# A change to a kernel

A Trainium2 kernel in raw Bass. Each change is traced through the code before it is run; then its result is given, and at the end why.

## The inputs

From the reference program:

~~~python
kernel_name = 'mk_conv_seq_d2_conv_nchw96_r2_7472c2'
~~~

The reference program's inputs, by name, type and shape:

~~~text
x: float32 [8, 48, 96, 96]
L0_conv_w_f: float32 [192, 96, 3, 3]
L0_conv_b_f: float32 [192]
L0_conv_w_b: float32 [192, 96, 3, 3]
L0_conv_b_b: float32 [192]
L0_conv_w_proj: float32 [48, 96]
L0_conv_gamma: float32 [48]
L0_conv_beta: float32 [48]
L1_conv_w_pw1: float32 [288, 48]
L1_conv_bn1_g: float32 [288]
L1_conv_bn1_b: float32 [288]
L1_conv_bn1_m: float32 [288]
L1_conv_bn1_v: float32 [288]
L1_conv_w_dw: float32 [288, 1, 3, 3]
L1_conv_bnd_g: float32 [288]
L1_conv_bnd_b: float32 [288]
L1_conv_bnd_m: float32 [288]
L1_conv_bnd_v: float32 [288]
L1_conv_w_pw2: float32 [48, 288]
L1_conv_bn2_g: float32 [48]
L1_conv_bn2_b: float32 [48]
L1_conv_bn2_m: float32 [48]
L1_conv_bn2_v: float32 [48]
L1_conv_w_mask: float32 [1, 48]
L1_conv_b_mask: float32 [1]
L1_conv_w_sal: float32 [288, 48]
L1_conv_b_sal: float32 [288]
~~~

## The kernel

This version passes the check below. Parts that the changes do not touch are left out, as marked.

~~~python
from contextlib import ExitStack
import numpy as np
import concourse.bass as bass
from concourse import mybir
F32 = mybir.dt.float32
F32R = mybir.dt.float32r
I32 = mybir.dt.int32
BF16 = mybir.dt.bfloat16
ACT = mybir.ActivationFunctionType
ALU = mybir.AluOpType
AX = mybir.AxisListType
B, C, H, W = 8, 48, 96, 96
HB = B // 2
HC = 48
HID = 288
P = 128
LO, HI = 0, 64
PX = H * W
NH = HB * W
WP = W + 2
HG = 96
NG = HID // HG
TOPK = 144
EPS = 1e-5
S1, T1, TAP, SD, TD, W2, NPAR = 0, 1, 2, 11, 12, 13, 64
UNITS = 3
UC = 64
CH = 8
CPX = CH * W
NCH = H // CH
X1_PART = 16 * W
X_PARTS = HB * PX // X1_PART
KEPT = 3
KEPT_PX = 2 * B * W
CONSTS = 3 * P + HG + 2 * UNITS * UC
ROW_B = B
P_IMAGES = (0, 4, 1, 5, 2, 6)
D_UNITS = (ROW_B, 3, 7)
D_IMAGES = D_UNITS[1:]
GROUPS = (0, 1, 3, 2)
W_A = 0
W_B = W_A + HB * P
W_DG = W_B + HB * 32
W_P2 = W_DG + len(P_IMAGES) * 9 * 32
FOLDED = 2 + 64
W_D2 = W_P2 + len(P_IMAGES) * 2 * FOLDED
W_B2 = W_D2 + len(D_IMAGES) * 64
W_PRM = W_B2 + 2 * P
W_PRB = W_PRM + 13 * (B + 1)
W_ZT = W_PRB + 4
WCOLS = W_ZT + 1
H1_PX = (CH + 2) * WP
SHARED = max(2 * KEPT * KEPT_PX, WCOLS + 5 * H1_PX + CPX)
def carved(shared, at, *shape):
    size = 1
    for n in shape:
        size *= n
    flat = shared[:, at:at + size]
    if len(shape) == 1:
        return flat
    if len(shape) == 2:
        return flat.rearrange("p (a b) -> p a b", a=shape[0])
    return flat.rearrange("p (n a b c) -> p n a b c", n=shape[0], a=shape[1], b=shape[2])
def at_least(eng, sem, value):
    if not isinstance(value, int) or value > 0:
        eng.wait_ge(sem, value)
def recurrence(nc, x_steps, w_gates, w_kinds, h_rows, x_lanes, x_parts, x_copied, h_kept, w_proj, wp, wp_loaded):
    STEPS = H
    SETS = 8
    FULL = B * WP
    XC = 16
    XR = C - XC
    KEEP = 40.0
    with ExitStack() as ctx:
        def sb(name, shape, dt=F32):
            return ctx.enter_context(nc.sbuf_tensor(name, shape, dt))
        def sem(name):
            return ctx.enter_context(nc.semaphore(name))
# ... lines 79 to 94 left out
        gates = [[ctx.enter_context(nc.psum_tensor(f"gates{p}{d}", [P, 2, 512], F32)) for d in range(2)] for p in range(2)]
# ... lines 96 to 112 left out
        def halves(p):
            return slice(HB * p, HB * p + HB)
        def lanes(d):
            return slice(HI * d, HI * d + HC)
        block = ctx.enter_context(nc.Block())
        def turns(eng, body):
            body(0, True, False)
            with eng.Fori(1, STEPS // 2 - 1) as i:
                body(i, False, False)
            body(STEPS // 2 - 1, False, True)
        def load_weights(eng, d):
            def src(row, lanes_by, count, tap, taps):
                a = w_gates[row:row + 1, 1 + tap, 2 * d:2 * d + 2, :]
                return bass.AP(tensor=a.tensor, offset=a.offset, ap=[[lanes_by * 28 * P, count]] + taps + [[1, 2 * P]])
# ... lines 127 to 131 left out
            for n in range(2):
                eng.dma_start(w_raw[base + n:base + 32:2, 3:6], src(even, 2, 16, 0, each)).then_inc(w_loaded[d], 16)
                eng.dma_start(w_raw[base + 32 + n:base + 64:2, 3:6], src(last, 1, 16, 0, each)).then_inc(w_loaded[d], 16)
            both = [[4 * P, 2]]
            eng.dma_start(w_raw[base:base + 32, 6], src(even, 2, 16, 0, both)).then_inc(w_loaded[d], 16)
            eng.dma_start(w_raw[base + 32:base + 64, 6], src(last, 1, 16, 0, both)).then_inc(w_loaded[d], 16)
            eng.dma_start(w_raw[base:base + 16, 7], src(even, 2, 16, 2, [])).then_inc(w_loaded[d], 16)
            eng.dma_start(w_raw[base + 16:base + 32, 7], src(last, 1, 16, 2, [])).then_inc(w_loaded[d], 16)
            eng.dma_start(w_raw[base + 32:base + 34, 7], w_gates[96:98, 0, 2 * d:2 * d + 2, :]).then_inc(w_loaded[d], 16)
        @block.sync
        def _(sp):
            def load_raw(t, e):
                for d in range(2):
                    a = x_steps[t, HI * d + XC:HI * d + C]
                    twice = bass.AP(tensor=a.tensor, offset=a.offset, ap=[[B * W, XR], [0, 2], [1, B * W]])
                    sp.dma_start(x_raw[e][HI * d:HI * d + HI].rearrange("p b w -> p (b w)"), twice).then_inc(raw_in[e], 16)
            def load_next(t, e):
                for d in range(2):
                    sp.dma_start(sig_o[e][HI * d + HC:HI * d + HI], x_steps[t, HI * d:HI * d + XC]).then_inc(next_in[e], 16)
            def shift(e):
                high = [x_both[e][HI * d:HI * d + HI:2].bitcast(F32).rearrange("p b w -> p (b w)") for d in range(2)]
                for d, a in enumerate(high):
                    own = x_taps[e][HI * d:HI * d + HI].bitcast(F32).rearrange("p b w -> p (b w)")[:, 0:FULL - 2]
                    two = bass.AP(tensor=a.tensor, offset=a.offset, ap=[a.ap[0], [1, 2], [1, FULL - 2]])
                    sp.dma_start(own, two).then_inc(taps_in[e], 16)
                for d, a in enumerate(high):
                    own = x_last[e][HI * d:HI * d + XR].bitcast(F32).rearrange("p b w -> p (b w)")
                    sp.dma_start(own, a).then_inc(last_in[e], 16)
            def store_h(i, e):
                for d in range(2):
                    two = i if d == 0 else i * -1 + (H // 2 - 1)
                    own = slice(HI * d, HI * d + HI)
                    row = e if d == 0 else 1 - e
                    if isinstance(two, int) and not KEPT <= two < H // 2 - KEPT:
                        to = h_kept[own, two if two < KEPT else two - H // 2 + 2 * KEPT, row]
                    else:
                        to = h_rows[two, own, row]
                    sp.dma_start(to, h_new[e][own]).then_inc(h_stored[e], 16)
            load_raw(0, 0)
            sp.wait_ge(dve_clear, 1)
# ... lines 172 to 217 left out
            def product(p, d, m, w, n, moving, start=False, stop=False):
                own = slice(HI * d, HI * d + HI)
                return nc.tensor.matmul(gates[p][d][:, m, 0:NH], w[own, n, m, :], moving[own], start=start, stop=stop)
# ... lines 221 to 270 left out
            def gate(out, p, d, m, col, func):
                at = slice(HI * d, HI * d + HC)
                return nc.scalar.activation(out[at], gates[p][d][col:col + HC, m, 0:NH].rearrange("p (b w) -> p b w", b=HB), func)
# ... lines 274 to 302 left out
            def cast_x(u, e, loaded):
                dve.wait_ge(raw_in[e], loaded)
                nc.vector.tensor_copy(x_both[e][:, :, 1:1 + W], x_raw[e][:]).then_inc(x_cast, 1)
            def finish_x(u, e):
                dve.wait_ge(x_cast, u + 1)
                nc.vector.scalar_tensor_tensor(x_both[e][:, :, 1:1 + W], x_both[e][:, :, 1:1 + W].bitcast(F32), minus[:, 0:1],
                                               x_raw[e][:], ALU.mult, ALU.add).then_inc(x_ready, 1)
            def split(q, e, p):
                b = halves(p)
                nc.vector.tensor_copy(state[1 - e][:, 0, b, 1:1 + W], h_new[e][:, b]).then_inc(hi_ready, 1)
                dve.wait_ge(hi_ready, q + 3)
                nc.vector.tensor_tensor(state[1 - e][:, 1, b, 1:1 + W], h_new[e][:, b],
                                        state[1 - e][:, 0, b, 1:1 + W].bitcast(F32), ALU.subtract).then_inc(lo_ready, 1)
# ... lines 316 to 400 left out
def projection(nc, h_rows, h_kept, wp, wp_loaded, y, stats):
    ROWS, BUFS = 2, 4
    TURN = ROWS * BUFS
    TURNS = H // TURN
    HERE = 2 * KEPT
    SHORT = -(-HERE // BUFS)
    with ExitStack() as ctx:
        def sem(name):
            return ctx.enter_context(nc.semaphore(name))
        h_in = [ctx.enter_context(nc.sbuf_tensor(f"h_in{n}", [P, ROWS, B, W], F32)) for n in range(BUFS)]
        ps = ctx.enter_context(nc.psum_tensor("proj", [P, TURN, 512], F32))
# ... lines 412 to 414 left out
        def pair_at(i, n):
            if isinstance(i, int) and BUFS * i + n < HERE:
                place = BUFS * i + n
                return place if place < KEPT else place - HERE + H // 2
            return i * BUFS + (n - KEPT)
        def row_at(i, k):
            return pair_at(i, k // ROWS) * ROWS + k % ROWS
        def loads_before(i, n):
            return i - sum(1 for j in range(SHORT) if BUFS * j + n < HERE)
        def turns(eng, body):
            for i in range(SHORT + 1):
                body(i)
            with eng.Fori(SHORT + 1, TURNS) as i:
                body(i)
        @block.sync
        def _(sp):
            def body(i):
                for n in range(BUFS):
                    if isinstance(i, int) and BUFS * i + n < HERE:
                        continue
                    if not isinstance(i, int) or loads_before(i, n):
                        sp.wait_ge(row_summed, TURN * (i - 1) + ROWS * (n + 1))
                    sp.dma_start(h_in[n][:], h_rows[pair_at(i, n)]).then_inc(h_loaded[n], 16)
            turns(sp, body)
# ... lines 439 to 458 left out
        def _(act):
            def body(i):
                for k in range(TURN):
                    act.wait_ge(row_summed, TURN * i + k + 1)
                    nc.scalar.activation(y[:, :, bass.ds(row_at(i, k), 1), :],
                                         ps[:, k, 0:NH].rearrange("p (b r w) -> p b r w", b=HB, r=1),
                                         ACT.Identity).then_inc(row_kept, 1)
            turns(act, body)
        @block.vector
        def _(dve):
            def body(i):
                for k in range(TURN):
                    dve.wait_ge(row_kept, TURN * i + k + 1)
                    nc.vector.bn_stats(stats[:, bass.ds(row_at(i, k) * 6, 6)],
                                       y[:, :, bass.ds(row_at(i, k), 1), :]).then_inc(row_measured, 1)
            turns(dve, body)
            dve.wait_ge(row_measured, H)
def residual(nc, shared, y, stats, consts, norms, x_parts, x_copied, sums, folded, prefetch, w_mask, b_mask, mask_rows, masks_stored,
             cst, ws, bs, par, loaded, place, passes, ident32, half_of):
    PART = X1_PART
    PARTS = X_PARTS
    BUFS = 6
    BLOCK = 512
    BLOCKS = PX // BLOCK
    with ExitStack() as ctx:
        def sb(name, shape, dt=F32):
            return ctx.enter_context(nc.sbuf_tensor(name, shape, dt))
        def sem(name):
            return ctx.enter_context(nc.semaphore(name))
# ... lines 488 to 499 left out
        logits = ctx.enter_context(nc.psum_tensor("logits", [P, 2, BLOCK], F32))
# ... lines 501 to 505 left out
        ident, ones = cst[:, P:2 * P], cst[:, 2 * P:3 * P]
        before = cst[:, 3 * P:3 * P + HG]
# ... lines 508 to 514 left out
        ps_s = ctx.enter_context(nc.psum_tensor("ps_s", [P, NG, B], F32))
        ps_b = [ctx.enter_context(nc.psum_tensor(f"ps_b{n}", [P, 512], F32)) for n in range(2)]
        ps_p = ctx.enter_context(nc.psum_tensor("ps_p", [P, NG, B], F32))
        ps_z = ctx.enter_context(nc.psum_tensor("ps_z", [P, C], F32))
        ps_t = ctx.enter_context(nc.psum_tensor("ps_t", [P, B], F32))
# ... lines 520 to 526 left out
        def load(sp, i):
            sp.dma_start(x_in[i % BUFS][:], x_parts[i]).then_inc(x_loaded[i % BUFS], 16)
        def own(i):
            return y[:, i % HB].rearrange("p r w -> p (r w)")[:, i // HB * PART:(i // HB + 1) * PART]
        @block.sync
        def _(sp):
# ... lines 533 to 538 left out
            for half in range(2):
                lanes = slice(64 * half, 64 * half + 64)
                sp.dma_start(w_one[lanes, 31:32], w_mask[lanes, 64 * half:64 * half + 1],
                             allow_slow_non_contiguous=True).then_inc(mask_loaded, 16)
            sp.dma_start(limit[:, 0:1], b_mask).then_inc(mask_loaded, 16)
            for i in range(2, PARTS):
# ... lines 545 to 553 left out
        def _(dve):
            count = [0]
            def then(ins):
                count[0] += 1
                ins.then_inc(step, 1)
                dve.wait_ge(step, count[0])
# ... lines 560 to 568 left out
            nc.vector.tensor_scalar(ratio[:, 0:1], half_stat[:, 0:1], half_stat[:, 0:1], -1.0, ALU.mult,
                                    ALU.mult).then_inc(side_step, 1)
            dve.wait_ge(side_step, 2)
            then(nc.vector.tensor_tensor(nv[:, 0, 7:8], ratio[:, 0:1], half_stat[:, 1:2], ALU.add))
# ... lines 573 to 579 left out
            then(nc.vector.tensor_tensor(folded[:, 0, :], ratio[:], nv[:, 1, :], ALU.mult))
            nc.vector.tensor_tensor(tmp[:], folded[:, 0, :], nv[:, 3, :], ALU.mult).then_inc(side_step, 1)
            dve.wait_ge(side_step, 3)
            then(nc.vector.tensor_tensor(folded[:, 1, :], nv[:, 2, :], tmp[:], ALU.subtract))
            dve.wait_ge(mask_loaded, 48)
            nc.vector.tensor_scalar(limit[:, 1:2], limit[:, 0:1], -1.0, None, ALU.mult).then_inc(limit_ready, 1)
            for i in range(PARTS):
                dve.wait_ge(relued, i + 1)
# ... lines 588 to 591 left out
            dve.wait_ge(added, PARTS)
            nc.vector.tensor_reduce(sums[:], part_sums[:].rearrange("p (n b) -> p b n", b=HB), AX.X, ALU.add).then_inc(sums_ready, 1)
            def do(ins, wait=True):
                d[0] += 1
                ins.then_inc(dve_did, 1)
                if wait:
                    dve.wait_ge(dve_did, d[0])
            dve.wait_ge(loaded, 80)
            nc.vector.tensor_scalar(scales[:], ident[0:C, 0:C], folded[0:C, 0, 6:7], None, ALU.mult).then_inc(scales_ready, 1)
            for g in range(NG):
                do(nc.vector.tensor_copy(par[:, g, S1:T1 + 1], folded[0:HG, :, g]), False)
# ... lines 603 to 610 left out
                                               ALU.is_gt, ALU.add, accum_out=above[:, g, b:b + 1]), False)
                marks["counted", b] = d[0]
            dve.wait_ge(dve_did, d[0])
            do(nc.vector.tensor_scalar(chosen[:], above[:], float(TOPK), None, ALU.is_lt))
            marks["chosen"] = d[0]
            dve.wait_ge(limit_ready, 1)
            dve.wait_ge(logits_done, 1)
            nc.vector.tensor_scalar(masks, logits[:], limit[:, 1:2], None, ALU.is_ge).then_inc(masks_ready, 1)
            nc.vector.tensor_reduce(ident32[:], ident.rearrange("p (k c) -> p c k", k=4), AX.X, ALU.add)
            nc.vector.tensor_reduce(half_of[:], ident.rearrange("p (i h k) -> p h i k", i=HB, h=2), AX.XY, ALU.add)
            dve.wait_ge(pe_did, marks_pe("places", 0))
            do(nc.vector.scalar_tensor_tensor(place[:], ps_p[0:HG], 1.0, chosen[:], ALU.add, ALU.mult))
            do(nc.vector.tensor_scalar(place[:], place[:], -1.0, None, ALU.add))
            do(nc.vector.tensor_reduce(most[:], ps_t[0:HG], AX.X, ALU.max))
            dve.wait_ge(scales_spread, 1)
            for g in range(NG):
                nc.vector.tensor_tensor(par[:, g, W2:W2 + C], par[:, g, W2:W2 + C], ps_z[0:HG], ALU.mult).then_inc(w2_scaled, 1)
            dve.wait_ge(w2_scaled, NG)
            do(nc.vector.tensor_scalar(passes[0:1, 0:1], most[0:1], float(TOPK), 1.0, ALU.is_gt, ALU.add))
        @block.scalar
        def _(act):
# ... lines 632 to 634 left out
            for i in range(PARTS):
                at = own(i)
                nc.scalar.activation(at, at, ACT.Relu, bias=folded[:, 1, 7:8],
                                     scale=folded[:, 0, 7:8]).then_inc(relued, 1)
            act.wait_ge(pe_did, 1)
            for g in range(NG):
                nc.scalar.activation(sal[:, g, :], ps_s[0:HG, g, :], ACT.Sigmoid, bias=bs[:, g:g + 1],
                                     scale=1.0 / PX).then_inc(act_did, 1)
            act.wait_ge(act_did, NG)
            for b in range(B):
# ... lines 645 to 650 left out
        def _(pe):
            pe.wait_ge(pairing_loaded, 16)
            pe.wait_ge(step, 3)
            nc.tensor.matmul(ps, pairing[:], moments[:], start=True, stop=True).then_inc(averaged, 1)
            pe.wait_ge(mask_loaded, 48)
            def block_of(j, pairs):
                for pair in pairs:
                    for half in range(2):
                        lanes = slice(64 * half, 64 * half + 64)
                        mm = nc.tensor.matmul(logits[32 * pair:32 * pair + 32, half, :], w_one[lanes, 31 - j:63 - j],
                                              y[lanes, pair].rearrange("p r w -> p (r w)")[:, BLOCK * j:BLOCK * (j + 1)],
                                              start=(j == 0), stop=(j == BLOCKS - 1), skip_group_check=True)
                if j == BLOCKS - 1 and pairs[-1] == HB - 1:
                    mm.then_inc(logits_done, 1)
            for j in range(BLOCKS - 3):
                if j % 3 == 0:
# ... lines 667 to 669 left out
            for j in range(BLOCKS - 3, BLOCKS):
                block_of(j, (0, 1))
            def did(mm, name):
                mm.then_inc(pe_did, 1)
                t[0] += 1
                assert t[0] == marks_pe(*name), name
# ... lines 676 to 683 left out
            pe.wait_ge(scales_ready, 1)
            nc.tensor.matmul(ps_z[0:HG, :], ones[0:C, 0:HG], scales[:], start=True, stop=True).then_inc(scales_spread, 1)
            for b in range(B):
                pe.wait_ge(spread_ready, b + 1)
# ... lines 688 to 704 left out
        def _(pool):
            nc.gpsimd.memset(w_one[:], 0.0).then_inc(one_clear, 1)
def marks_pe(what, n):
    if what == "sal":
        return 1
    if what == "spread":
        return 2 + n
    if what == "places":
        return 2 + B
def gather(nc, shared, cst, par, w1, place, folded, packs, packs_stored, passes, ident32, half_of):
    ORDER = [pair + HB * half for pair in range(HB) for half in range(2)]
    FOLD = C + 2
    with ExitStack() as ctx:
        def sb(name, shape, dt=F32):
            return ctx.enter_context(nc.sbuf_tensor(name, shape, dt))
        def sem(name):
            return ctx.enter_context(nc.semaphore(name))
# ... lines 722 to 724 left out
        wt, spare = (carved(shared, n * WCOLS, WCOLS) for n in range(2))
        ps_w = [ctx.enter_context(nc.psum_tensor(f"ps_w{n}", [P, 512], F32)) for n in range(2)]
        ps_q = [ctx.enter_context(nc.psum_tensor(f"ps_q{n}", [P, 512], F32)) for n in range(2)]
        ps_tail = ctx.enter_context(nc.psum_tensor("ps_tail", [P, 512], F32))
# ... lines 729 to 733 left out
        ODD = len(P_IMAGES) // 2
        def odd_before(n):
            return min(max(n, 0) // 2, ODD)
        def tile(q):
            return spare if q else wt
        def repeated(ap, count):
            return bass.AP(tensor=ap.tensor, offset=ap.offset, ap=[ap.ap[0], [0, count]] + list(ap.ap[1:]))
        @block.sync
        def _(sp):
            n = sp.value_load(passes[0:1, 0:1], min_val=1, max_val=2)
            with sp.If(n > 1):
                sp.wait_ge(cleared, 2)
                sp.wait_ge(w1_copied, 2 * HB)
                sp.wait_ge(diagonal, 2 * len(P_IMAGES))
                sp.wait_ge(last_copied, 2)
                sp.wait_ge(folds_copied, 2 * ODD)
                sp.dma_start(packs, spare[:]).then_inc(packs_stored, 16)
                sp.wait_ge(packs_stored, 16)
        @block.gpsimd
        def _(pool):
            def program(q):
                nc.gpsimd.memset(tile(q)[:, W_B:W_B + HB * 32], 0.0)
                nc.gpsimd.memset(tile(q)[:, W_P2:W_PRM], 0.0).then_inc(cleared, 1)
            program(0)
            n = pool.value_load(passes[0:1, 0:1], min_val=1, max_val=2)
            with pool.If(n > 1):
                program(1)
        @block.tensor
        def _(pe):
            def program(q):
                for k, b in enumerate(ORDER):
                    pair, half = b % HB, b // HB
                    if half == 0:
                        pe.wait_ge(onehot_ready, (B + 1) * q + k + 2)
                        at_least(pe, w1_copied, HB * q + pair - 1)
                        for g in range(NG):
                            for h in range(2):
                                mm = nc.tensor.matmul(ps_w[pair % 2][64 * h:64 * h + 64, 0:TOPK], w1[:, g, :],
                                                      onehot[:, g, pair + HB * h, :], start=(g == 0), stop=(g == NG - 1),
                                                      skip_group_check=True)
                        mm.then_inc(w1_gathered, 1)
                    at_least(pe, params_ready, B * q + k - 1)
                    at_least(pe, copied_out, (B - ODD) * q + max(k - 1, 0) - odd_before(k - 1))
                    at_least(pe, folds_copied, ODD * q + odd_before(k - 1))
                    for g in range(NG):
                        for m in range(2):
                            mm = nc.tensor.matmul(ps_q[k % 2][64 * m:64 * m + 64, 0:NPAR], onehot[:, g, b, 64 * m:64 * m + 64],
                                                  par[:, g, :], start=(g == 0), stop=(g == NG - 1), skip_group_check=True)
                    mm.then_inc(gathered, 1)
                at_least(pe, last_copied, q)
                pe.wait_ge(onehot_ready, (B + 1) * (q + 1))
                for turn in range(2):
                    for g in range(NG):
                        for i in range(HB):
                            lane = 32 * ((i + 2 * turn) % HB)
                            mm = nc.tensor.matmul(ps_tail[lane:lane + 32, NPAR * turn:NPAR * (turn + 1)],
                                                  onehot_b[:, g, i, :, :], par[:, g, :],
                                                  start=(g == 0), stop=(g == NG - 1), skip_group_check=True)
                mm.then_inc(tail_gathered, 1)
            n = pe.value_load(passes[0:1, 0:1], min_val=1, max_val=2)
            program(0)
# ... lines 795 to 797 left out
        def _(act):
            def program(q):
                act.wait_ge(cleared, q + 1)
                for pair in range(HB):
# ... lines 802 to 804 left out
                    for half in range(2):
                        own, to = slice(64 * half, 64 * half + 64), W_B + 32 * pair + 16 * half
                        last = nc.scalar.activation(tile(q)[own, to:to + 16], got[own, P:TOPK], ACT.Copy)
                    last.then_inc(w1_copied, 1)
                    if pair < ODD:
                        k = 2 * pair + 1
# ... lines 811 to 823 left out
        def _(dve):
            def program(q):
# ... lines 826 to 841 left out
                for k, b in enumerate(ORDER):
                    dve.wait_ge(gathered, B * q + k + 1)
                    got = ps_q[k % 2]
                    nc.vector.tensor_copy(w[:, W_PRM + 13 * b:W_PRM + 13 * b + 13], got[:, 0:W2]).then_inc(params_ready, 1)
                    if b in P_IMAGES:
                        u = P_IMAGES.index(b)
# ... lines 848 to 858 left out
                        to = W_DG + 32 * 9 * u
                        nc.vector.tensor_tensor(w[:, to:to + 32 * 9].rearrange("p (t k) -> p t k", t=9),
                                                repeated(ident32[:], 9), taps, ALU.mult).then_inc(diagonal, 1)
                    else:
                        u = D_IMAGES.index(b)
                        nc.vector.tensor_copy(w[:, W_D2 + 64 * u:W_D2 + 64 * u + C], got[:, W2:W2 + C]).then_inc(copied_out, 1)
                dve.wait_ge(tail_gathered, q + 1)
                nc.vector.tensor_copy(w[:, W_PRM + 13 * B:W_PRM + 13 * B + 13], ps_tail[:, 0:W2])
                for turn in range(2):
                    for half in range(2):
                        to = W_B2 + P * turn + 64 * half
                        nc.vector.tensor_scalar(w[:, to:to + C], ps_tail[:, NPAR * turn + W2:NPAR * turn + W2 + C],
                                                half_of[:, half:half + 1], None, ALU.mult)
                for x in range(2):
                    for h in range(2):
                        own = slice(64 * h, 64 * h + 64)
                        turn = x ^ h
                        nc.vector.tensor_copy(w[own, W_PRB + 2 * x:W_PRB + 2 * x + 2],
                                              ps_tail[own, NPAR * turn + SD:NPAR * turn + TD + 1])
                if q == 0:
                    nc.vector.tensor_copy(w[:, W_ZT:W_ZT + 1], folded[:, 1, 6:7]).then_inc(last_copied, 1)
                else:
# ... lines 881 to 885 left out
def bottleneck(nc, shared, y, out_lanes, packs, passes, mask_rows, masks_stored):
    NP, ND, NZ = len(P_IMAGES) // 2, len(D_UNITS), len(GROUPS)
    JOBS = 9
    with ExitStack() as ctx:
        def sb(name, shape, dt=F32):
            return ctx.enter_context(nc.sbuf_tensor(name, shape, dt))
        def sem(name):
            return ctx.enter_context(nc.semaphore(name))
        mask = sb("mask", [P, CPX], BF16)
        wt = carved(shared, 0, WCOLS)
        h1 = [carved(shared, WCOLS + H1_PX * n, CH + 2, WP) for n in range(5)] + [sb("h1_5", [P, CH + 2, WP])]
        h1p, h1d = h1[0:4], h1[4:6]
        acc = [sb(f"acc{n}", [P, CPX]) for n in range(ND)]
        h2p = [carved(shared, WCOLS + 5 * H1_PX, 2, NH)] + [sb(f"h2p{n}", [P, 2, NH]) for n in (1, 2)]
        h2b = sb("h2b", [P, 2, NH])
# ... lines 901 to 903 left out
        ps1 = ctx.enter_context(nc.psum_tensor("ps1", [P, 2, 512], F32))
        psd = ctx.enter_context(nc.psum_tensor("psd", [P, 4, 512], F32))
        ps2 = ctx.enter_context(nc.psum_tensor("ps2", [P, 2, 512], F32))
# ... lines 907 to 911 left out
        pw1_done, relu1_done, prod_done, chain, acc_done, relu2_done = (
            sem(n) for n in ("pw1_done", "relu1_done", "prod_done", "chain", "acc_done", "relu2_done"))
        taps_done, relu2p_done, h2p_read = sem("taps_done"), sem("relu2p_done"), sem("h2p_read")
        pw2_done, zm_done = sem("pw2_done"), sem("zm_done")
        def par(unit, col):
            return wt[:, W_PRM + 13 * unit + col:W_PRM + 13 * unit + col + 1]
        def rows(ap):
            return ap.rearrange("p (m r w) -> p m r w", m=2, w=W)
        def window(h1, tap):
            dy, dx = divmod(tap, 3)
            return h1[:, dy:dy + CH, dx:dx + W].rearrange("p (m r) w -> p m r w", m=2)
        def span(c, r):
            first, last = CH * c - 1 + 5 * r, CH * c + 4 + 5 * r
            lo, hi = max(first, 0), min(last, H)
            return lo, hi, 5 * r + lo - first
        FIRST_PAIR, SECOND_PAIR, DVE_PAIR, THIRD_PAIR = 0, 1, 3, 2
        AT = {SECOND_PAIR: 0, DVE_PAIR: 2, THIRD_PAIR: 4, FIRST_PAIR: 6}
        def job(c, slot, r=0):
            return 3 + JOBS * (c - 1 if slot == FIRST_PAIR else c) + AT[slot] + r if c or slot != FIRST_PAIR else r
        def job_b(c):
            return 2 + JOBS * c
        def group(c, g):
            return NZ * c + g
        ALL_JOBS = JOBS * NCH
        LATE = group(NCH - 1, NZ - 2)
        LAST = group(NCH - 1, NZ - 1)
        def bank_of(j, n):
            return (ps1[:, n], psd[:, n], psd[:, 2 + n])[j if j < 3 else 0]
        def sums_of(n):
            return ps1 if n == LAST else ps2
        ALL_D, ALL_P, ALL_Z = ND * NCH, NP * NCH, NZ * NCH
        def pair_of(b, c):
            return NP * c + P_IMAGES.index(b) // 2
        def h1_of(b, c):
            if b in P_IMAGES:
                return h1p[P_IMAGES.index(b) % 2 + 2 * (pair_of(b, c) % 2)]
            return h1d[(ND * c + D_UNITS.index(b)) % 2]
        def over_passes(eng, one_pass):
            one_pass(0)
            n = eng.value_load(passes[0:1, 0:1], min_val=1, max_val=2)
            with eng.If(n > 1):
                one_pass(1)
        block = ctx.enter_context(nc.Block())
        @block.sync
        def _(sp):
# ... lines 957 to 975 left out
            with sp.If(npass > 1):
                sp.wait_ge(out_added, 16 * (ALL_Z - 1))
                sp.wait_ge(late_added, 16)
                sp.dma_start(wt[:], packs).then_inc(w_in, 16)
                masks(1)
                sp.wait_ge(w_in, 32)
        @block.tensor
        def _(pe):
            def one_pass(o):
                J, D, PU, Z = ALL_JOBS * o, ALL_D * o, ALL_P * o, ALL_Z * o
                def begin(j, bank):
                    if j not in (1, 2):
                        at_least(pe, relu1_done, 2 * (J + j) + bank)
                def pw1(c, pair, r):
                    j = job(c, pair, r)
                    lo, hi, _ = span(c, r)
                    for half in range(2):
                        own = slice(64 * half, 64 * half + 64)
                        begin(j, half)
                        mm = nc.tensor.matmul(bank_of(j, half)[:, 0:(hi - lo) * W], wt[own, W_A + P * pair:W_A + P * (pair + 1)],
                                              y[own, pair, lo:hi, :], start=True, stop=True)
                    mm.then_inc(pw1_done, 1)
                def pw1_b(c):
                    for r in range(2):
                        lo, hi, _ = span(c, r)
                        begin(job_b(c), r)
                        for pair in range(HB):
                            mm = nc.tensor.matmul(bank_of(job_b(c), r)[32 * pair:32 * pair + 32, 0:(hi - lo) * W],
                                                  wt[:, W_B + 32 * pair:W_B + 32 * (pair + 1)],
                                                  y[:, pair, lo:hi, :], start=True, stop=True)
                    mm.then_inc(pw1_done, 1)
                def taps(c, k, these):
                    s = NP * c + k
# ... lines 1009 to 1023 left out
                    if these[-1] == 8:
                        mm.then_inc(taps_done, 1)
                def pw2(c, g):
                    n, pair = group(c, g), GROUPS[g]
# ... lines 1028 to 1032 left out
                    if pair < NP:
                        s = NP * c + pair
                        pe.wait_ge(relu2p_done, 2 * (PU + s) + 3)
                        for i in range(2):
                            for half in range(2):
                                for m in range(2):
                                    own = slice(64 * m, 64 * m + 64)
                                    to = W_P2 + FOLDED * (2 * (2 * pair + half) + i) + 2
                                    mm = nc.tensor.matmul(to_sums[64 * half:64 * half + 64, m, 0:NH], wt[own, to:to + 64],
                                                          h2p[(2 * s + half) % 3][own, i, :], start=(i == 0), stop=False,
                                                          skip_group_check=True)
                        mm.then_inc(h2p_read, 1)
                    else:
                        pe.wait_ge(relu2_done, D + ND * c + D_UNITS.index(pair + HB) + 2)
                        for m in range(2):
                            for half in range(2):
                                d = D_UNITS.index(pair + HB * half)
                                to = W_D2 + 64 * D_IMAGES.index(pair + HB * half)
                                nc.tensor.matmul(to_sums[64 * half:64 * half + 64, m, 0:NH], wt[:, to:to + 64],
                                                 acc[d][:, m * NH:(m + 1) * NH], start=True, stop=False,
                                                 skip_group_check=True)
                    if pair < NP:
                        pe.wait_ge(relu2_done, D + ND * c + 2)
                    for m in range(2):
                        lane = 32 * ((pair + 2 * m) % HB)
                        mm = nc.tensor.matmul(to_sums[:, m, 0:NH], wt[lane:lane + 32, W_B2 + P * m:W_B2 + P * (m + 1)],
                                              h2b[lane:lane + 32, m, :], start=False, stop=True, skip_group_check=True)
                    mm.then_inc(pw2_done, 1)
                pe.wait_ge(w_in, 16 * o + 16)
                pw1(0, FIRST_PAIR, 0)
                pw1(0, FIRST_PAIR, 1)
                pw1_b(0)
                for c in range(NCH):
                    pw1(c, SECOND_PAIR, 0)
                    if c:
                        pw2(c - 1, 1)
# ... lines 1069 to 1103 left out
        def _(act):
# ... lines 1105 to 1109 left out
            def one_pass(o):
                J, D, PU, Z = ALL_JOBS * o, ALL_D * o, ALL_P * o, ALL_Z * o
                none = bass.AP(tensor=zero[:].tensor, offset=zero[:].offset, ap=[zero[:].ap[0], [0, W]])
                def clear_edge(h1, c, r):
                    if c == 0 and r == 0:
                        nc.scalar.activation(h1[:, 0, 1:1 + W], none, ACT.Copy)
                    if c == NCH - 1 and r == 1:
                        nc.scalar.activation(h1[:, CH + 1, 1:1 + W], none, ACT.Copy)
                def free(b, c):
                    if b in P_IMAGES:
                        act.wait_ge(taps_done, PU + max(pair_of(b, c) - 1, 0) + 1)
                    else:
                        d = ND * c + D_UNITS.index(b)
                        act.wait_ge(acc_done, D + max(d - 1, 0) + 1)
                        act.wait_ge(prod_done, D + max(d - 1, 0) + 1)
                def keep(b, c, r, bank):
                    h1 = h1_of(b, c)
                    lo, hi, first = span(c, r)
                    clear_edge(h1, c, r)
                    return nc.scalar.activation(h1[:, first:first + hi - lo, 1:1 + W],
                                                bank[:, 0:(hi - lo) * W].rearrange("p (r w) -> p r w", w=W), ACT.Relu,
                                                bias=par(b, T1), scale=par(b, S1))
                def relu1(c, pair, r):
                    j = job(c, pair, r)
                    act.wait_ge(pw1_done, J + j + 2)
                    for half in range(2):
                        b = pair + HB * half
                        if r == 0:
                            free(b, c)
                        keep(b, c, r, bank_of(j, half)).then_inc(relu1_done, 1)
                def relu1_b(c):
                    act.wait_ge(pw1_done, J + job_b(c) + 2)
                    free(ROW_B, c)
                    for r in range(2):
                        keep(ROW_B, c, r, bank_of(job_b(c), r)).then_inc(relu1_done, 1)
                def product(c, s, j):
                    d = ND * c + s
                    act.wait_ge(relu1_done, 2 * (J + j) + 3)
                    if s == 0:
                        act.wait_ge(relu2_done, D + max(ND * (c - 1), -1) + 2)
                    elif c:
                        act.wait_ge(pw2_done, Z + group(c - 1, 2) + 2)
                    nc.scalar.activation(rows(acc[s][:]), window(h1d[d % 2], 0), ACT.Copy,
                                         scale=par(D_UNITS[s], TAP)).then_inc(prod_done, 1)
                def relu2(c, s):
                    d = ND * c + s
                    act.wait_ge(acc_done, D + d + 2)
                    a = acc[s]
                    if s:
                        b = D_UNITS[s]
                        nc.scalar.activation(a[:], a[:], ACT.Relu, bias=par(b, TD), scale=par(b, SD)).then_inc(relu2_done, 1)
                        return
                    if c:
                        act.wait_ge(pw2_done, Z + group(c - 1, 3) + 2)
                    nc.scalar.activation(h2b[:, 0, :], a[:, 0:NH], ACT.Relu, bias=par(ROW_B, TD), scale=par(ROW_B, SD))
                    for x in range(2):
                        own, to = slice(64 * x, 64 * x + 64), slice(64 * (1 - x), 64 * (1 - x) + 64)
                        col = W_PRB + 2 * x
                        last = nc.scalar.activation(h2b[to, 1, :], a[own, NH:2 * NH], ACT.Relu, bias=wt[own, col + 1:col + 2],
                                                    scale=wt[own, col:col + 1])
                    last.then_inc(relu2_done, 1)
                def relu2p(c, k, x):
                    s = NP * c + k
                    if x == 0:
                        act.wait_ge(taps_done, PU + s + 2)
                    at_least(act, h2p_read, PU + s - 1 + x)
                    for i in range(2):
                        col = W_P2 + FOLDED * (2 * (2 * k + x) + i)
                        last = nc.scalar.activation(h2p[(2 * s + x) % 3][:, i, :], psd[:, 2 * x + i, 0:NH], ACT.Relu,
                                                    bias=wt[:, col + 1:col + 2], scale=wt[:, col:col + 1])
                    last.then_inc(relu2p_done, 1)
                act.wait_ge(w_in, 16 * o + 16)
                relu1(0, FIRST_PAIR, 0)
# ... lines 1183 to 1218 left out
        def _(dve):
            dve.sem_inc(acc_done, 1)
            dve.sem_inc(zm_done, 1)
            def one_pass(o):
                D, Z = ALL_D * o, ALL_Z * o
                TAPS = 8
                def add_taps(c, s, these):
                    d = ND * c + s
                    if these[0] == 1:
                        dve.wait_ge(prod_done, D + d + 2)
                    for tap in these:
                        if tap > 1:
                            dve.wait_ge(chain, (TAPS - 1) * (D + d) + tap - 1)
                        a = rows(acc[s][:])
                        nc.vector.scalar_tensor_tensor(a, window(h1d[d % 2], tap), par(D_UNITS[s], TAP + tap), a, ALU.mult,
                                                       ALU.add).then_inc(acc_done if tap == TAPS else chain, 1)
                def masked(c, g):
                    n = group(c, g)
                    dve.wait_ge(pw2_done, Z + n + 2)
                    dve.wait_ge(mask_in, 32 * (Z + n + 1))
                    if n != LATE:
                        at_least(dve, out_added, 16 * ((ALL_Z - 1) * o + n - (n == LAST)))
                    zm, m = (v[:].rearrange("p (m n) -> p m n", m=2) for v in (z_late if n == LATE else z, mask))
                    nc.vector.scalar_tensor_tensor(zm, sums_of(n)[:, :, 0:NH], wt[:, W_ZT:W_ZT + 1], m, ALU.add,
                                                   ALU.mult).then_inc(zm_done, 1)
                FIRST, SECOND = (1, 2, 3, 4), (5, 6, 7, 8)
                dve.wait_ge(w_in, 16 * o + 16)
# ... lines 1246 to 1263 left out
        def _(pool):
# ... lines 1265 to 1269 left out
            def one_pass(o):
                Z = ALL_Z * o
                for n in range(ALL_Z):
# ... lines 1273 to 1278 left out
                    pool.dma_start(out_lanes[:, at:at + CPX], (z_late if late else z)[0:HI + C],
                                   accum_op=ALU.add).then_inc(late_added if late else out_added, 16)
                pool.wait_ge(out_added, 16 * (ALL_Z - 1) * (o + 1))
                pool.wait_ge(late_added, 16 * (o + 1))
            over_passes(pool, one_pass)
def build(nc, x_steps, x_lanes, w_gates, w_kinds, w_proj, norms, consts, w_sal, b_sal, hid, w_pw1, w_mask, b_mask, out):
    h_rows = nc.dram_tensor("h_rows", [H // 2, P, 2, B, W], F32).ap()
    packs = nc.dram_tensor("packs", [P, WCOLS], F32).ap()
    mask_rows = nc.dram_tensor("mask_rows", [2, HB, PX], BF16).ap()
    x_parts = nc.dram_tensor("x_parts", [X_PARTS, P, X1_PART], F32).ap()
    with ExitStack() as ctx:
        def sb(name, shape, dt=F32):
            return ctx.enter_context(nc.sbuf_tensor(name, shape, dt))
        x_copied, wp_loaded = (ctx.enter_context(nc.semaphore(name)) for name in ("x_copied", "wp_loaded"))
# ... lines 1293 to 1296 left out
        sums = sb("sums", [P, HB])
        folded = sb("folded", [P, 2, 8])
        passes = sb("passes", [1, 1], I32)
        packs_stored = ctx.enter_context(nc.semaphore("packs_stored"))
        masks_stored = ctx.enter_context(nc.semaphore("masks_stored"))
        y = sb("y", [P, HB, H, W])
        with ExitStack() as own:
            stats = own.enter_context(nc.sbuf_tensor("stats", [P, 6 * H], F32))
            projection(nc, h_rows, h_kept, wp, wp_loaded, y, stats)
            cst = own.enter_context(nc.sbuf_tensor("cst", [P, CONSTS], F32))
            par = own.enter_context(nc.sbuf_tensor("par", [HG, NG, NPAR], F32))
            w1 = own.enter_context(nc.sbuf_tensor("w1", [HG, NG, 64], F32))
            place = own.enter_context(nc.sbuf_tensor("place", [HG, NG, B], F32))
            ident32 = own.enter_context(nc.sbuf_tensor("ident32", [P, 32], F32))
            half_of = own.enter_context(nc.sbuf_tensor("half_of", [P, 2], F32))
            ws = own.enter_context(nc.sbuf_tensor("ws", [P, 2, NG, HG], F32))
            bs = own.enter_context(nc.sbuf_tensor("bs", [HG, NG], F32))
            loaded = own.enter_context(nc.semaphore("selection_loaded"))
            def prefetch(sp):
                for to, src in ((cst, consts), (ws, w_sal), (bs, b_sal), (par, hid), (w1, w_pw1)):
                    sp.dma_start(to[:], src).then_inc(loaded, 16)
            residual(nc, shared, y, stats, consts, norms, x_parts, x_copied, sums, folded, prefetch, w_mask, b_mask, mask_rows,
                     masks_stored, cst, ws, bs, par, loaded, place, passes, ident32, half_of)
            gather(nc, shared, cst, par, w1, place, folded, packs, packs_stored, passes, ident32, half_of)
        bottleneck(nc, shared, y, out, packs, passes, mask_rows, masks_stored)
def kernel(x, L0_conv_w_f, L0_conv_b_f, L0_conv_w_b, L0_conv_b_b, L0_conv_w_proj, L0_conv_gamma, L0_conv_beta,
# ... lines 1323 to 1328 left out
    def arr(a):
        return np.ascontiguousarray(a)
    def halves(a):
        out = np.zeros((P,) + a.shape[1:], np.float32)
        out[LO:LO + C] = a
        out[HI:HI + C] = a
        return out
# ... lines 1336 to 1364 left out
    for kind, (one, mid, two) in enumerate(((L1_conv_bn1_v, L1_conv_bnd_v, L1_conv_bn2_v),
                                            (L1_conv_bn1_g, L1_conv_bnd_g, L1_conv_bn2_g),
                                            (L1_conv_bn1_b, L1_conv_bnd_b, L1_conv_bn2_b),
                                            (L1_conv_bn1_m, L1_conv_bnd_m, L1_conv_bn2_m))):
# ... lines 1369 to 1375 left out
    for half in range(2):
# ... lines 1377 to 1410 left out
    args = [nc.dram_tensor(name, a.shape, mybir.dt.from_np(a.dtype), kind="ExternalInput").ap() for name, a in ins.items()]
    args.append(nc.dram_tensor("out", (HI + C, HB * PX), F32, kind="ExternalOutput").ap())
# ... lines 1413 to 1417 left out
~~~

## The check

Each version is built for the chip and then run in the instruction-level simulator with its race detector on. The run must end, and the outputs must be finite and agree with the reference within bounds. A version can fail by a data race, a semaphore race, a deadlock, NaN or inf, wrong values, a read of memory that it has not written, or a refusal by the build. The simulator fills memory that was never written with NaN and refuses most reads of bytes that still belong to an earlier tile.

## Change 1, to the kernel above

~~~diff
--- before.py
+++ after.py
@@ -45,7 +45,7 @@
 FOLDED = 2 + 64
 W_D2 = W_P2 + len(P_IMAGES) * 2 * FOLDED
 W_B2 = W_D2 + len(D_IMAGES) * 64
-W_PRM = W_B2 + 2 * P
+W_PRM = W_B2 + 8 * C + 16
 W_PRB = W_PRM + 13 * (B + 1)
 W_ZT = W_PRB + 4
 WCOLS = W_ZT + 1
@@ -617,7 +617,7 @@
             dve.wait_ge(logits_done, 1)
             nc.vector.tensor_scalar(masks, logits[:], limit[:, 1:2], None, ALU.is_ge).then_inc(masks_ready, 1)
             nc.vector.tensor_reduce(ident32[:], ident.rearrange("p (k c) -> p c k", k=4), AX.X, ALU.add)
-            nc.vector.tensor_reduce(half_of[:], ident.rearrange("p (i h k) -> p h i k", i=HB, h=2), AX.XY, ALU.add)
+            nc.vector.tensor_reduce(half_of[:], ident.rearrange("p (a g k) -> p g a k", a=2, g=4), AX.XY, ALU.add)
             dve.wait_ge(pe_did, marks_pe("places", 0))
             do(nc.vector.scalar_tensor_tensor(place[:], ps_p[0:HG], 1.0, chosen[:], ALU.add, ALU.mult))
             do(nc.vector.tensor_scalar(place[:], place[:], -1.0, None, ALU.add))
@@ -865,10 +865,10 @@
                 dve.wait_ge(tail_gathered, q + 1)
                 nc.vector.tensor_copy(w[:, W_PRM + 13 * B:W_PRM + 13 * B + 13], ps_tail[:, 0:W2])
                 for turn in range(2):
-                    for half in range(2):
-                        to = W_B2 + P * turn + 64 * half
+                    for g in range(4):
+                        to = W_B2 + C * (4 * turn + g)
                         nc.vector.tensor_scalar(w[:, to:to + C], ps_tail[:, NPAR * turn + W2:NPAR * turn + W2 + C],
-                                                half_of[:, half:half + 1], None, ALU.mult)
+                                                half_of[:, g:g + 1], None, ALU.mult)
                 for x in range(2):
                     for h in range(2):
                         own = slice(64 * h, 64 * h + 64)
@@ -992,8 +992,10 @@
                     for half in range(2):
                         own = slice(64 * half, 64 * half + 64)
                         begin(j, half)
-                        mm = nc.tensor.matmul(bank_of(j, half)[:, 0:(hi - lo) * W], wt[own, W_A + P * pair:W_A + P * (pair + 1)],
-                                              y[own, pair, lo:hi, :], start=True, stop=True)
+                        for part in range(2):
+                            to, col = slice(64 * part, 64 * part + 64), W_A + P * pair + 64 * part
+                            mm = nc.tensor.matmul(bank_of(j, half)[to, 0:(hi - lo) * W], wt[own, col:col + 64],
+                                                  y[own, pair, lo:hi, :], start=True, stop=True, skip_group_check=True)
                     mm.then_inc(pw1_done, 1)
                 def pw1_b(c):
                     for r in range(2):
@@ -1044,19 +1046,23 @@
                         mm.then_inc(h2p_read, 1)
                     else:
                         pe.wait_ge(relu2_done, D + ND * c + D_UNITS.index(pair + HB) + 2)
-                        for m in range(2):
+                        for i in range(2):
                             for half in range(2):
-                                d = D_UNITS.index(pair + HB * half)
-                                to = W_D2 + 64 * D_IMAGES.index(pair + HB * half)
-                                nc.tensor.matmul(to_sums[64 * half:64 * half + 64, m, 0:NH], wt[:, to:to + 64],
-                                                 acc[d][:, m * NH:(m + 1) * NH], start=True, stop=False,
-                                                 skip_group_check=True)
+                                for m in range(2):
+                                    own = slice(64 * (m ^ i), 64 * (m ^ i) + 64)
+                                    d = D_UNITS.index(pair + HB * half)
+                                    to = W_D2 + 64 * D_IMAGES.index(pair + HB * half)
+                                    nc.tensor.matmul(to_sums[64 * half:64 * half + 64, m, 0:NH], wt[own, to:to + 64],
+                                                     acc[d][own, m * NH:(m + 1) * NH], start=(i == 0), stop=False,
+                                                     skip_group_check=True)
                     if pair < NP:
                         pe.wait_ge(relu2_done, D + ND * c + 2)
-                    for m in range(2):
-                        lane = 32 * ((pair + 2 * m) % HB)
-                        mm = nc.tensor.matmul(to_sums[:, m, 0:NH], wt[lane:lane + 32, W_B2 + P * m:W_B2 + P * (m + 1)],
-                                              h2b[lane:lane + 32, m, :], start=False, stop=True, skip_group_check=True)
+                    for half in range(2):
+                        for m in range(2):
+                            rows_of = 64 * (pair // 2 ^ m)
+                            own, to = slice(rows_of, rows_of + 64), W_B2 + C * (4 * m + 2 * (pair % 2) + half)
+                            mm = nc.tensor.matmul(to_sums[64 * half:64 * half + 64, m, 0:NH], wt[own, to:to + 64],
+                                                  h2b[own, m, :], start=False, stop=True, skip_group_check=True)
                     mm.then_inc(pw2_done, 1)
                 pe.wait_ge(w_in, 16 * o + 16)
                 pw1(0, FIRST_PAIR, 0)
@@ -1308,7 +1314,7 @@
             w1 = own.enter_context(nc.sbuf_tensor("w1", [HG, NG, 64], F32))
             place = own.enter_context(nc.sbuf_tensor("place", [HG, NG, B], F32))
             ident32 = own.enter_context(nc.sbuf_tensor("ident32", [P, 32], F32))
-            half_of = own.enter_context(nc.sbuf_tensor("half_of", [P, 2], F32))
+            half_of = own.enter_context(nc.sbuf_tensor("half_of", [P, 4], F32))
             ws = own.enter_context(nc.sbuf_tensor("ws", [P, 2, NG, HG], F32))
             bs = own.enter_context(nc.sbuf_tensor("bs", [HG, NG], F32))
             loaded = own.enter_context(nc.semaphore("selection_loaded"))
~~~

### Trace

1. The hunks in order:
   - `W_PRM` moves from `W_B2 + 256` to `W_B2 + 8 * C + 16`, which is `W_B2 + 400`.
   - `half_of` is reduced with a `(a g k)` view into four columns.
   - The tail of `gather` writes eight blocks of 48 columns instead of four blocks at 64-column spacing.
   - `pw1` splits its 128 output columns into two matmuls of 64.
   - The D branch of `pw2` splits its 128 contraction rows into two halves, with `start=(i == 0)`.
   - The folded W_B2 product uses 64 rows and 64 output partitions instead of 32 rows and 128.
   - `half_of` becomes `[P, 4]`.
   - No semaphore is added or removed.

2. Layout in floats:
   - `W_B`=512, `W_DG`=640, `W_P2`=640+1728=2368, `W_D2`=2368+792=3160, `W_B2`=3160+128=3288.
   - `W_PRM` goes 3544 to 3688, `W_PRB` becomes 3805, `W_ZT` 3809, and `WCOLS` goes 3666 to 3810.
   - Every later user takes its place by name: `par`, `wt[own, col + 1:col + 2]`, `packs`.
   - The two packs in `gather` end at 7620. `SHARED` is max(9216, 3810+4900+768=9478), so both fit and `shared` grows by 576 bytes.

3. Is there SBUF space for 576 bytes?
   - Printed bottleneck residents: `y` 147456, `shared` 37912, `mask` 1536, `h1_5` 3920, `acc` 9216, two `h2p` 6144, `h2b` 3072. These come to 209256.
   - Printed projection residents: 147456 + 37912 + `h_in` 24576 + `stats` 2304 = 212248.
   - The Trainium skill's SBUF page gives about 208 KiB usable (212992) after the DMA scratch, and 224 KiB active.
   - `sums`, `folded` and `passes` add 84 bytes before padding, so the projection reaches about 212332.
   - `wp` and lines 412 to 414 and 1293 to 1296 are left out, as are those of `z` and `z_late` at 901 to 903.
   - If both `z` buffers are separate fp32 tiles, the version before the change already needs 208680 + 6144 = 214824, above 208 KiB, and its limit would have to be higher. Their placement is not shown.
   - The total therefore cannot be formed. What is printed stays under the stricter limit, and the remainder is a residual risk.

4. Does the new `half_of` match the lanes?
   - `ident` is viewed with column number a*64 + g*16 + k, reduced over a and k. So `half_of[p, g]` is 1 exactly where (p // 16) % 4 == g.
   - The view has sizes 2*4*16=128 and the output `[P, 4]` matches the allocation. The readers take `half_of[:, g:g + 1]` for g in 0..3, all written.

5. Do the rows chosen in `pw2` hold the right pair?
   - `ps_tail` places pair i of turn m at lane 32*((i+2m)%4), and inside it 16*half + k.
   - The 64-row block of that lane is (pair//2) ^ m, its sub-block is pair%2, so g = 2*(pair%2)+half.
   - Pair 0, m=0: old lane 0, new rows 0:64, g=half. Pair 1, m=1: old lane 96, new rows 64:128, g=2+half. Pair 2, m=0: old lane 64, new rows 64:128, g=half. Pair 3, m=1: old lane 32, new rows 0:64, g=2+half. All agree.
   - The block `W_B2 + C * (4 * m + 2 * (pair % 2) + half)` is the one written with `turn`=m and that g. The other 48 rows are multiplied by zero weights.
   - The added `h2b` rows are written: `h2b[:, 0, :]` covers all partitions and the `x` loop covers both halves of `h2b[to, 1, :]`, before `relu2_done`.

6. A read of 64 columns over blocks of 48: which bytes are the extra 16?
   - For blocks 0 to 6 they are the first columns of the next block, written before `last_copied`.
   - For block 7 they are columns 384 to 399, inside `memset(tile(q)[:, W_P2:W_PRM], 0.0)`, since `W_PRM` is `W_B2 + 400`. Nothing is unwritten.
   - The extra columns land on output partitions 48 to 63 of each half. Those lanes were zero before and now receive finite sums.
   - Rows 48 to 63 of `out_lanes` are padding between `LO + C` and `HI`. The host's extraction is left out, but `halves` writes only `LO:LO+C` and `HI:HI+C`, so these rows hold no channel. The values stay finite.

7. DVE order in the tail:
   - The eight `tensor_scalar` writes are disjoint, C wide, from `W_B2` to `W_B2 + 384`.
   - They follow `dve.wait_ge(tail_gathered, q + 1)`. The memset's ordering against DVE writes in this range rests on left-out lines 826 to 841; the range's owner has not changed.
   - Each has one PSUM tensor input and an SBUF scalar, which is legal for this engine.

8. `pw1` split:
   - For part 0 and 1, output partitions 0:64 and 64:128 of the same bank take weight columns `W_A + P*pair + 64*part`. This is the same 128 outputs.
   - `start=True` clears whole quadrants 0-1, then 2-3, so neither clears the other's bits.
   - `begin(j, half)` still precedes both writes. `pw1_done` rides on the last matmul, and the PE page states that matmuls complete in program order.
   - Row tile `half` always writes bank `half`, so two row tiles do not meet in a bank here.

9. D branch:
   - For pair 3, m=0: i=0 uses rows 0:64, i=1 rows 64:128. For m=1 the order reverses. Both halves of `acc[d]` are summed once.
   - Each (half, m) region is its own bank and quadrant pair, so its `start` at i=0 clears nothing else.
   - The waits on `relu2_done` are unchanged and cover all rows of `acc` for units 1 and 2. Unit 0, earlier on the scalar engine, covers `h2b`.

10. Could row tiles collide in PSUM?
    - The PSUM page warns that different row tiles must not write one bank × quadrant at once.
    - The sequence at the turn of i: (h0,m0,r0), (h0,m1,r1), (h1,m0,r0), (h1,m1,r1), then (h0,m0,r1). The same bank and quadrants were last written four matmuls earlier.
    - The nearest different row tile in bank 0 is two before, on other quadrants.
    - Pair 3 ends with row 1-m in bank m, and the folded product also takes rows 64*(1^m), so no change there. Pairs 0 and 1 keep row m.
    - Pair 2 switches row tiles: its last P-branch matmul is (h1,m1,r1) and the folded first is (h0,m0,r1). Bank 0 quadrants 0-1 were last written by (h0,m0,r0) or (h0,m1) steps at least three matmuls earlier.
    - In-order completion on the PE queue leaves the accumulation order right; the timing distance is the remaining margin.

11. Accumulation and release: the folded matmuls use `start=False`, onto bits set by the branch above in the same quadrants. `pw2_done` sits on the last of four, after all reads of `h2b` and `acc`, so `relu2`'s `group(c - 1, 3) + 2` and `product`'s `group(c - 1, 2) + 2` still protect the overwrites.

12. Forecast: the algebra, waits and memory ranges close. The riskiest new access is the 64-wide read of block 7, closed by the memset up to the new `W_PRM`. The open risks are SBUF space, where hidden tensors decide, then row-tile timing in PSUM. A pass is expected.

Verdict before the run: it passes the check (chance of passing: 77 in 100).

### Result

The version failed with a data race.

~~~text
PsumBankConflict: PSUM bank conflict (core 0): PE WRITE(ps2) and the earlier PE WRITE(ps2) both use PSUM bank 6, partitions 0-31, and nothing orders them: the earlier instruction is PE instruction #11778 and engine PE is only synchronized with PE instructions through #11729. PSUM collision: two Tensor Engine matmuls from different row tiles (stationary operands at SBUF partitions 0 and 64, tiling mode 64x64) write the same PSUM bank quadrant (partitions 0-63 and 0-63) without ordering. The PE array runs different row tiles of one tiling mode concurrently; on trn2 this is NRT error 1004 (PSUM_COLLISION) at 4 or more fp32 columns per matmul and silently wrong sums at 1-2 columns.
Prior Instruction I-4534 :  PE Matmult wait:S[relu2_done]>=4 out=[dt.float32@ps2_set:[[1024, 64], [1, 384]]] in=[dt.float32@acc1_set:[[768, 64], [1, 384]], dt.float32@shared_set+3160:[[9478, 64], [1, 64]]] start_tensor_calc=True stop_tensor_calc=False tile_size=(64, 64) tile_position=(0, 0) 
Current Instruction I-4538 :  PE Matmult out=[dt.float32@ps2_set:[[1024, 64], [1, 384]]] in=[dt.float32@acc1_set+49152:[[768, 64], [1, 384]], dt.float32@shared_set+609752:[[9478, 64], [1, 64]]] start_tensor_calc=False stop_tensor_calc=False tile_size=(64, 64) tile_position=(64, 0) 
~~~

## Trying a fix

Bank 6 is written from row tile 0 by prior I-4534 and row tile 64 by current I-4538. Offset 3160 is `W_D2`, `acc1` is unit 1, and `relu2_done` >= 4 gives pair 3, c=0. I-4534 is (half 0, m 0, i 0); four matmuls later comes the same region with i=1. `own = slice(64 * (m ^ i), ...)` set this off: the old contraction had one 128-row tile. Step 10 counted distance as margin, but program order does not order different row tiles. Pair 2 has the same slip: its P branch uses row tile m in bank m, its folded product 1-m. Both switches need a completion wait on PE. `h2p_read` already counts P branches; the D switch needs its own semaphore. Waits keep every 64-row tile.

~~~diff
--- before.py
+++ after.py
@@ -913,4 +913,5 @@
             sem(n) for n in ("pw1_done", "relu1_done", "prod_done", "chain", "acc_done", "relu2_done"))
         taps_done, relu2p_done, h2p_read = sem("taps_done"), sem("relu2p_done"), sem("h2p_read")
+        half_added = sem("half_added")
         pw2_done, zm_done = sem("pw2_done"), sem("zm_done")
         def par(unit, col):
@@ -1053,9 +1054,14 @@
                                     d = D_UNITS.index(pair + HB * half)
                                     to = W_D2 + 64 * D_IMAGES.index(pair + HB * half)
-                                    nc.tensor.matmul(to_sums[64 * half:64 * half + 64, m, 0:NH], wt[own, to:to + 64],
-                                                     acc[d][own, m * NH:(m + 1) * NH], start=(i == 0), stop=False,
-                                                     skip_group_check=True)
+                                    mm = nc.tensor.matmul(to_sums[64 * half:64 * half + 64, m, 0:NH], wt[own, to:to + 64],
+                                                          acc[d][own, m * NH:(m + 1) * NH], start=(i == 0), stop=False,
+                                                          skip_group_check=True)
+                            if i == 0:
+                                mm.then_inc(half_added, 1)
+                                pe.wait_ge(half_added, NCH * o + c + 1)
                     if pair < NP:
                         pe.wait_ge(relu2_done, D + ND * c + 2)
+                        if pair // 2:
+                            pe.wait_ge(h2p_read, PU + s + 1)
                     for half in range(2):
                         for m in range(2):
~~~

One `half_added` must come per c, but the increment's indentation decides that. If it sits inside the `half` loop, it fires twice per c and the waits count wrong. Apart from that, matmuls complete in order, so an increment on the last one covers its four regions. `h2p_read` stands at `PU + s + 1` after pair 2. Both producers precede their waits on PE, so no deadlock is expected. Hidden PSUM users and row padding remain risks. Chance of passing: 62 in 100.

The patched version passed the check.

The pass confirms that the wait on `half_added` orders the D branch's two row tiles, so the patch cures the fault; the patched version was not run on a chip. The 64-row tiles stay, but the first i=1 matmul waits for all four i=0 regions, so no i=1 matmul can overlap an i=0 matmul. Within one i the two row tiles write different banks and stay unordered. Pair 2's `h2p_read` wait was not tested alone; its count assumes the group order of `pw2` calls, partly left out.

## Why change 1 failed

The PSUM page leaves it to software to synchronize row tiles that write one bank, and the check asks for an order wherever they share a quadrant and a tiling mode. Queue order is not that order. Before the change, `wt[:, to:to + 64]` with all rows of `acc[d]` gave each region one matmul in the D branch, with no row tile to switch there. A chip is exposed: the page gives error 1004 at 4 or more columns where row tiles overlap; whether these overlap in time was not run.

The trace in hindsight. Step 10 reached the exact sequence and closed it wrongly: "the timing distance is the remaining margin". The PSUM page it cites asks software to synchronize row tiles, and the TensorE page shows row tiles running concurrently with starts about 4 ns apart. The printed `m ^ i` loop has no wait between i=0 and i=1, which was enough to forecast a race.

The same step met pair 2's folded product, which switches to rows `64 * (pair // 2 ^ m)` on a bank last written from rows `64 * m`. That is a likely second conflict; no run showed it, and the patched version puts a wait there. The step also names (h0,m1) as a possible last writer of bank 0, but (h0,m1) writes bank 1.

Step 9 checked the sum and the clearing of bits, but not the row tiles. Step 12 is false where it says that the waits close, since no wait stood between the two row tiles.

To carry over. When matmuls use different row tiles of one tiling mode, whether within one contraction or in products that accumulate on each other, list for every PSUM bank and quadrant which row tile writes it, and require a wait or an explicit drain wherever that tile changes. A gap of a few matmuls on the PE queue is not an order.
